# Loading the projection, router, base and expert weights, and splitting the first two, during the last attention groups instead of after the attention-to-FFN boundary

A Trainium2 kernel in raw Bass, reviewed for correctness before it was run.

## The reference

~~~python
import numpy as np
import jax
import jax.numpy as jnp
def _softmax(x, axis=-1):
    return jax.nn.softmax(x, axis=axis)
def _gelu(x):
    return jax.nn.gelu(x, approximate=True)
def _silu(x):
    return jax.nn.silu(x)
def _sigmoid(x):
    return jax.nn.sigmoid(x)
def _layernorm(x, axis=-1, eps=1e-05):
    m = jnp.mean(x, axis=axis, keepdims=True)
    v = jnp.var(x, axis=axis, keepdims=True)
    return (x - m) / jnp.sqrt(v + eps)
def _scatter_add(tgt, idx, src, axis=0):
    return tgt.at[idx].add(src)
def _segment_sum(src, seg, n):
    return jax.ops.segment_sum(src, seg, n)
kernel_name = 'mk_seq_postln_d1_jaxref_r8_20e676'
def setup_inputs(seed: int=0):
    np.random.seed(seed)
    _w = jnp.asarray
    def _L0_attn_setup():
        import jax, jax.numpy as jnp
        import numpy as np
        N_HEAD = 32
        ROPE_BASE = 10000.0
        def _rope_cos_sin(T, n_elem, dtype):
            theta = 1.0 / ROPE_BASE ** (jnp.arange(0, n_elem, 2, dtype=dtype) / n_elem)
            seq_idx = jnp.arange(T, dtype=dtype)
            idx_theta = jnp.outer(seq_idx, theta)
            idx_theta2 = jnp.concatenate([idx_theta, idx_theta], axis=-1)
            return (jnp.cos(idx_theta2), jnp.sin(idx_theta2))
        def _apply_rope(x, cos, sin):
            d2 = x.shape[-1] // 2
            rot = jnp.concatenate([-x[..., d2:], x[..., :d2]], axis=-1)
            return x * cos + rot * sin
        key = jax.random.key(seed)
        k1, k2, k3, k4 = jax.random.split(key, 4)
        B, T, C = (1, 256, 512)
        s_in = 1.0 / np.sqrt(C)
        return {'x': jax.random.normal(k1, (B, T, C), jnp.float32), 'w_attn': jax.random.normal(k2, (3 * C, C), jnp.float32) * s_in, 'w_proj': jax.random.normal(k3, (C, C), jnp.float32) * s_in, 'adapter_wte': jax.random.normal(k4, (10, C), jnp.float32), 'gating': jnp.ones((1,), jnp.float32)}
    _L0_attn_in = _L0_attn_setup()
    def _L0_ffn_setup():
        import jax, jax.numpy as jnp
        import numpy as np
        TOP_K = 2
        SCALING = 32.0 / 64.0
        key = jax.random.key(seed)
        ks = jax.random.split(key, 6)
        Bsz, S, Din, Dout, R, E = (4, 256, 512, 512, 64, 16)
        x = jax.random.normal(ks[0], (Bsz, S, Din), dtype=jnp.float32)
        base_w = jax.random.normal(ks[1], (Dout, Din), dtype=jnp.float32) * 0.02
        base_b = jax.random.normal(ks[2], (Dout,), dtype=jnp.float32) * 0.02
        A = jax.random.normal(ks[3], (R, Din), dtype=jnp.float32) * (1.0 / np.sqrt(Din))
        B = jax.random.normal(ks[4], (E, Dout, R), dtype=jnp.float32) * 0.02
        router_w = jax.random.normal(ks[5], (E, Din), dtype=jnp.float32) * 0.02
        return {'x': x, 'base_w': base_w, 'base_b': base_b, 'A': A, 'B': B, 'router_w': router_w}
    _L0_ffn_in = _L0_ffn_setup()
    _d = {'L0_attn_x': _L0_attn_in['x'], 'L0_attn_w_attn': _L0_attn_in['w_attn'], 'L0_attn_w_proj': _L0_attn_in['w_proj'], 'L0_attn_adapter_wte': _L0_attn_in['adapter_wte'], 'L0_attn_gating': _L0_attn_in['gating'], 'L0_ffn_base_w': _L0_ffn_in['base_w'], 'L0_ffn_base_b': _L0_ffn_in['base_b'], 'L0_ffn_A': _L0_ffn_in['A'], 'L0_ffn_B': _L0_ffn_in['B'], 'L0_ffn_router_w': _L0_ffn_in['router_w']}
    _x0 = _d['L0_attn_x']
    _d['L0_attn_x'] = jax.random.normal(jax.random.fold_in(jax.random.key(seed), 1), (2, 1024, 512), dtype=_x0.dtype)
    del _x0
    return _d
def reference(L0_attn_x, L0_attn_w_attn, L0_attn_w_proj, L0_attn_adapter_wte, L0_attn_gating, L0_ffn_base_w, L0_ffn_base_b, L0_ffn_A, L0_ffn_B, L0_ffn_router_w):
    def _L0_attn_ref(x, w_attn, w_proj, adapter_wte, gating):
        import jax, jax.numpy as jnp
        import numpy as np
        N_HEAD = 32
        ROPE_BASE = 10000.0
        def _rope_cos_sin(T, n_elem, dtype):
            theta = 1.0 / ROPE_BASE ** (jnp.arange(0, n_elem, 2, dtype=dtype) / n_elem)
            seq_idx = jnp.arange(T, dtype=dtype)
            idx_theta = jnp.outer(seq_idx, theta)
            idx_theta2 = jnp.concatenate([idx_theta, idx_theta], axis=-1)
            return (jnp.cos(idx_theta2), jnp.sin(idx_theta2))
        def _apply_rope(x, cos, sin):
            d2 = x.shape[-1] // 2
            rot = jnp.concatenate([-x[..., d2:], x[..., :d2]], axis=-1)
            return x * cos + rot * sin
        B, T, C = x.shape
        H = N_HEAD
        hd = C // H
        qkv = jnp.einsum('btc,oc->bto', x, w_attn)
        q, k, v = jnp.split(qkv, 3, axis=-1)
        q = q.reshape(B, T, H, hd).transpose(0, 2, 1, 3)
        k = k.reshape(B, T, H, hd).transpose(0, 2, 1, 3)
        v = v.reshape(B, T, H, hd).transpose(0, 2, 1, 3)
        cos, sin = _rope_cos_sin(T, hd, x.dtype)
        q = _apply_rope(q, cos, sin)
        k = _apply_rope(k, cos, sin)
        scores = jnp.einsum('bhqd,bhkd->bhqk', q, k) / jnp.sqrt(jnp.asarray(hd, x.dtype))
        causal = jnp.tril(jnp.ones((T, T), bool))
        scores = jnp.where(causal, scores, jnp.asarray(-jnp.inf, x.dtype))
        attn = jax.nn.softmax(scores, axis=-1)
        y = jnp.einsum('bhqk,bhkd->bhqd', attn, v)
        aT = adapter_wte.shape[0]
        prefix = adapter_wte[None]
        aqkv = jnp.einsum('btc,oc->bto', prefix, w_attn)
        _, ak, av = jnp.split(aqkv, 3, axis=-1)
        ak = ak.reshape(1, aT, H, hd).transpose(0, 2, 1, 3)
        av = av.reshape(1, aT, H, hd).transpose(0, 2, 1, 3)
        ascores = jnp.einsum('bhqd,xhkd->bhqk', q, ak) / jnp.sqrt(jnp.asarray(C, x.dtype))
        ascores = gating[0] * jax.nn.softmax(ascores.astype(jnp.float32), axis=-1).astype(q.dtype)
        y = y + jnp.einsum('bhqk,xhkd->bhqd', ascores, av)
        y = y.transpose(0, 2, 1, 3).reshape(B, T, C)
        return jnp.einsum('btc,oc->bto', y, w_proj)
    def _L0_ffn_ref(x, base_w, base_b, A, B, router_w):
        import jax, jax.numpy as jnp
        import numpy as np
        TOP_K = 2
        SCALING = 32.0 / 64.0
        base_out = jnp.einsum('bsi,oi->bso', x, base_w) + base_b
        res_hidden = jnp.einsum('bsi,ri->bsr', x, A)
        logits = jnp.einsum('bsi,ei->bse', x, router_w)
        probs = jax.nn.softmax(logits, axis=-1)
        topw, topi = jax.lax.top_k(probs, TOP_K)
        topw = topw / (jnp.sum(topw, axis=-1, keepdims=True) + 1e-06)
        num_experts = B.shape[0]
        combine = jnp.sum(jax.nn.one_hot(topi, num_experts, dtype=x.dtype) * topw[..., None], axis=-2)
        delta = jnp.einsum('bse,bsr,eor->bso', combine, res_hidden, B)
        return base_out + delta * SCALING
    x = L0_attn_x
    x = _layernorm(x + _L0_attn_ref(x, L0_attn_w_attn, L0_attn_w_proj, L0_attn_adapter_wte, L0_attn_gating), axis=-1)
    x = _layernorm(x + _L0_ffn_ref(x, L0_ffn_base_w, L0_ffn_base_b, L0_ffn_A, L0_ffn_B, L0_ffn_router_w), axis=-1)
    return x
_drawn_inputs = setup_inputs
def setup_inputs(seed=0):
    import zlib
    import numpy as np
    out = dict(_drawn_inputs(seed))
    spreads = {}
    factors = {'L0_ffn_base_b': 3.179}
    for name, (base, spread) in spreads.items():
        noise = np.random.default_rng([zlib.crc32(name.encode()), seed]).standard_normal(out[name].shape)
        drawn = base * np.exp(spread * noise) if base else spread * noise
        out[name] = jnp.asarray(drawn.astype(out[name].dtype))
    for name, factor in factors.items():
        out[name] = (out[name] * factor).astype(out[name].dtype)
    return out
~~~

## The kernel before

This version passed the check below.

Parts that the change does not touch are left out, as marked.

~~~python
from contextlib import ExitStack
import concourse.bass as bass
from concourse import mybir
F32 = mybir.dt.float32
F32R = mybir.dt.float32r
I32 = mybir.dt.int32
BF16 = mybir.dt.bfloat16
ALU = mybir.AluOpType
ACT = mybir.ActivationFunctionType
AX = mybir.AxisListType
NB, T, C, H = 2, 1024, 512, 32
HD = C // H
J = 10
E, R = 16, 64
P = 128
CC = C // P
TT = 512
NTT = T // TT
BANK = 512
HG = 4
GB = H // HG
G = NB * GB
QT = T // P
PARTS = 3
TERMS = [(0, 0), (0, 1), (0, 2), (1, 0), (1, 1), (2, 0)]
KR = len(TERMS) * HD
KX = KR + 2
NEG = -3.0e38
VW = 32
EPS = 1e-5
NEWTON = 3
NORM_STEPS = 4 + 3 * NEWTON
HEAD_START = {"yadd": ("gp", 2), "uf": ("pe", 4), "tm": ("ve", 8), "ro": ("ve", 2), "rem": ("gp", 2), "p3": ("gp", 2), "vr": ("act", 2),
              "asub": ("ve", 2), "xh": ("act", 2), "xl": ("ve", 2), "pst0": ("sp", 16), "pst1": ("sp", 16)}
MAX_BANKS = [
# ... lines 36 to 45 left out
NMB = len(MAX_BANKS)
NMX = HG * NMB
LEAD = NMB
NORM = [(0, 4), (4, 4)]
ROWS_LAG = 3
LAG = 2
NORM_STEP = 4
ORDER = [0, 7, 1, 6, 2, 5, 3, 4]
CHUNKS = [-(-(T - kb * P) // BANK) for kb in ORDER]
SCORE_BANKS = HG * sum(CHUNKS)
SCORE_BUFS, MAX_BUFS = 3, 3
assert SCORE_BANKS % SCORE_BUFS == 0
assert LAG == 2
LAST_TILE = [max((k for k in range(BANK // P * (n + 1))), key=ORDER.index) for n in range(T // BANK)]
assert ORDER[0] == 0
NORM_COLUMNS = 1200
BANK_EVERY = (HG * P * QT * (QT + 1) - len(NORM) * NORM_COLUMNS) // NMX
NTC = NB * QT
CW = [("w_projT", 0), ("base_wT", 0), ("arT", 0), ("B_T", 0), ("B_T", CC)]
def runs(pick):
    out, r = [], 0
    while r < len(TERMS):
        n = 1
        while r + n < len(TERMS) and TERMS[r + n][pick] == TERMS[r + n - 1][pick] + 1:
            n += 1
        out.append((r, n, TERMS[r][pick]))
        r += n
    return out
GROUP_LOADS = len(runs(0)) + len(runs(1))
class Group:
    def __init__(self, g, m, v):
        self.g, self.m, self.v, self.fixed = g, m, v, isinstance(g, int)
    def plus(self, n):
        return Group(self.g + n, (self.m + n) % 3, self.v + (self.m + n) // 3)
    def has(self, n):
        return not self.fixed or 0 <= self.g + n < G
def value_pieces(kb):
    return [(max(q0, kb * P), q0 + BANK) for q0 in range(0, T, BANK) if kb * P < q0 + BANK]
def items(gr):
    todo = ([(1, w) for w in range(LEAD, NMX)] if gr.has(1) else []) + ([(2, w) for w in range(LEAD)] if gr.has(2) else [])
    out, off, rows_in = [], 0, None
    def bank_items(n):
        nonlocal off, rows_in
        for _ in range(n):
            if rows_in == 0 or (rows_in is not None and not todo):
                out.append(("rows", 1, off))
                off += 1
                rows_in = None
            if not todo:
                return
            n_, w = todo.pop(0)
            out.append(("max", n_, w, off))
            off += 1
            if rows_in is not None:
                rows_in -= 1
            if (n_, w) == (1, NMX - 1):
# ... lines 102 to 104 left out
    for st in range(QT):
        back = -1 if st < LAG else 0
        kv = ORDER[(st - LAG) % QT]
        values = [("pv", back, kv) + v for v in value_pieces(kv)] if gr.has(back) else []
        chunks = HG * CHUNKS[st]
        for c in range(chunks):
            h, c0 = divmod(c, CHUNKS[st])
            work = [(("score", st, h, c0), min(BANK, T - ORDER[st] * P - c0 * BANK))]
            for n, v in enumerate(values):
                if c + 1 == -(-chunks * (n + 1) // (len(values) + 1)):
                    work.append((v, HG * (v[4] - v[3])))
# ... lines 116 to 134 left out
PRO = NMX + 1 + (LEAD if G > 1 else 0)
# ... lines 136 to 138 left out
STEADY = USE0[2] - USE0[1]
assert STEADY % MAX_BUFS == 0 and all(USE0[n + 1] - USE0[n] == STEADY for n in range(1, G - 2))
PSM_TOTAL = USE0[G] + len(NORM)
# ... lines 142 to 168 left out
def build(nc, d):
    with ExitStack() as ctx:
        def sem(name):
            return ctx.enter_context(nc.semaphore(name))
        def psum(name, cols, dt=F32):
            return ctx.enter_context(nc.psum_tensor(name, [P, cols], dt))
        def sb(stack, name, shape, dt=F32):
            return stack.enter_context(nc.sbuf_tensor(name, shape, dt))
        q_parts = nc.dram_tensor("q_parts", (NB * H, PARTS, HD, T), BF16, kind="Internal").ap()
        k_parts = nc.dram_tensor("k_parts", (NB * H, PARTS, HD, T), BF16, kind="Internal").ap()
# ... lines 179 to 256 left out
        def half(i, dt=None):
            return bank[i // 2][:, 512 * (i % 2):512 * (i % 2) + 512]
        def max_out(i):
            return half(SCORE_BUFS + i)
        block = ctx.enter_context(nc.Block())
        s = {}
        def at(eng, name, value, apart=False):
            if isinstance(value, int) and value <= 0:
                return
            value = value + HEAD_START.get(name, (None, 0))[1]
            eng.wait_ge(S(name), value)
            if apart and not isinstance(value, int):
                eng.sem_inc(S("carrier"), 1)
        def give_head_start(eng, who):
# ... lines 271 to 273 left out
        def S(name):
            if name not in s:
                s[name] = sem(name)
            return s[name]
        def three(pe, out, lh, ll, rh, rl, first, last):
            pe.matmul(out, lh, rh, start=first, stop=False)
            pe.matmul(out, ll, rh, start=False, stop=False)
            return pe.matmul(out, lh, rl, start=False, stop=last)
        NU = 4
        NV = 12
        TILES = NB * NTT
        xT_d = d["xT"].rearrange("(c p) t -> p c t", p=P)
        wT_d = d["w_attnT"].rearrange("(c p) n -> p c n", p=P)
        y_flat = y_all[:].rearrange("p g q n -> p (g q n)")
        v_flat = v_all[:].rearrange("p g q n -> p (g q n)")
        wst = [v_flat[:, i * CC * C:(i + 1) * CC * C].rearrange("p (c n) -> p c n", c=CC) for i in range(2)]
        def cw_dst(n):
            return [(wph[:], wpl[:], C), (wfh[:], wfl[:], C), (arh[:], arl[:], R + E),
                    (wbh[:, 0:CC], wbl[:, 0:CC], C), (wbh[:, CC:], wbl[:, CC:], C)][n]
        w_raw = y_flat[:, 0:CC * 3 * C].rearrange("p (c n) -> p c n", c=CC)
        @block.sync
        def _(sp):
            give_head_start(sp, "sp")
            for i in range(3):
                sp.dma_start(w_raw[:, :, i * C:(i + 1) * C], wT_d[:, :, i * C:(i + 1) * C]).then_inc(S(f"w{i}_ld"), 16)
                if i == 0:
                    sp.dma_start(at_raw[:], d["adapterT"].rearrange("(c p) j -> p c j", p=P)).then_inc(S("c_ld"), 16)
                    sp.dma_start(cs[:], d["cos_sin"]).then_inc(S("c_ld"), 16)
                    sp.dma_start(ident[:], d["ident"]).then_inc(S("c_ld"), 16)
                    sp.dma_start(akm[:], d["akm"]).then_inc(S("c_ld"), 16)
                    sp.dma_start(avm[:], d["avm"]).then_inc(S("c_ld"), 16)
                    sp.dma_start(cmask[:], d["cmask"]).then_inc(S("c_ld"), 16)
                    sp.dma_start(gate[:], d["gating"].partition_broadcast(P)).then_inc(S("c_ld"), 16)
            def load_x(b, u, tau):
# ... lines 308 to 320 left out
            def load_group(gr):
                if not (gr.fixed and gr.g < 3):
                    at(sp, "sc", SCORE_BANKS * (gr.g - 2))
                for dst, src, pick in ((qs[gr.m], q_parts, 0), (ks[gr.m], k_parts, 1)):
                    for r, n, p0 in runs(pick):
                        sp.dma_start(dst[HD * r:HD * (r + n), :, :],
                                     src[bass.ds(gr.g * HG, HG), p0:p0 + n].rearrange("h s d t -> (s d) h t")
                                     ).then_inc(S(f"grp{gr.m}"), 16)
            def load_first():
# ... lines 330 to 342 left out
                    else:
                        load_x(NB - 1 - b, 0, tau + 1)
                        for j in range(NU):
                            if (b, j) == (NB - 1, NU - 1):
                                load_first()
                            store_unit(b, u, tau, j)
            def store_max(gr, use):
                at(sp, "mr", use + 1)
                sp.dma_start(qs[gr.m][KR:KX].rearrange("s h (q t) -> s (h q) t", t=P), mrow[gr.m][:]
                             ).then_inc(S(f"mrow{gr.m}"), 16)
            at(sp, "vf", NV * TILES)
            load_group(Group(1, 1, 0))
            for n in range(2):
                at(sp, f"pst{n}", 16 * 6 * TILES * 2)
            sp.nop().then_inc(S("boundary_b"), 1)
            def sp_group(gr):
                if gr.has(2):
                    load_group(gr.plus(2))
                for it in items(gr)[0]:
                    if it[0] == "rows":
                        store_max(gr.plus(1), use_of(gr, it[2])[0])
            store_max(Group(0, 0, 0), NMX)
            drive(sp, sp_group)
            at(sp, "boundary_c", 4)
            sp.dma_start(bias[:], d["base_b"].partition_broadcast(P)).then_inc(S("cc_ld"), 16)
            sp.dma_start(rev[:], d["rev"]).then_inc(S("cc_ld"), 16)
            for n, (name, k0) in enumerate(CW):
                if n >= 2:
                    at(sp, "cwh", n - 1)
                    at(sp, "cwl", n - 1)
                src = d[name].rearrange("(c p) n -> p c n", p=P)[:, k0:k0 + CC]
                sp.dma_start(wst[n % 2][:, :, 0:cw_dst(n)[2]], src).then_inc(S(f"cw{n % 2}_ld"), 16)
            x_d, o_d = d["x"], d["out"]
            def load_xin(t, m):
                at(sp, "x1", t - 1)
                sp.dma_start(xin[m][:], x_d[bass.ds(t * P, P), :]).then_inc(S(f"xin{m}"), 16)
            def store_out(t, m):
                at(sp, "fin", t + 1)
                sp.dma_start(o_d[bass.ds(t * P, P), :], outb[m][:]).then_inc(S(f"ost{m}"), 16)
            load_xin(0, 0)
            def sp_c(j, m):
                if not isinstance(j, int) or j + 1 < NTC:
                    load_xin(j + 1, 1 - m)
                if not isinstance(j, int) or j >= 2:
                    store_out(j - 2, m)
            drive_tiles(sp, sp_c)
            for m in range(2):
                at(sp, f"ost{m}", 16 * NTC // 2)
        @block.gpsimd
        def _(gp):
            give_head_start(gp, "gp")
            def remainders(tau, j):
                n = 4 * tau + j
                at(gp, "p1", n + 1)
                at(gp, "p3", n)
                gp.tensor_tensor(rem[:], rope[j % 2][:], part[j % 2][:, 0], ALU.subtract).then_inc(S("rem"), 1)
                at(gp, "p2", n + 1)
                at(gp, "rem", n + 1)
                gp.tensor_tensor(part[j % 2][:, 2], rem[:], part[j % 2][:, 1], ALU.subtract).then_inc(S("p3"), 1)
            with gp.Fori(0, NB) as b:
                for u in range(NTT):
# ... lines 404 to 408 left out
            for i in range(3):
                gp.memset(vb[i][:, :, :, HD:HD + 1], 1.0).then_inc(S("vset"), 1)
                gp.memset(vb[i][:, :, :, HD + 1:VW], 0.0).then_inc(S("vset"), 1)
            for i in range(3):
                at(gp, "vset", 6 + i)
# ... lines 414 to 420 left out
            def gp_group(gr):
                for st, kb in enumerate(ORDER):
                    i = st - NORM_STEP - 1
                    if 0 <= i < len(NORM) and gr.has(-1):
# ... lines 425 to 455 left out
        def _(act):
            give_head_start(act, "act")
            for i in range(3):
                at(act, f"w{i}_ld", 16)
                act.copy(wh[:, :, i * C:(i + 1) * C], w_raw[:, :, i * C:(i + 1) * C]).then_inc(S("wh"), 1)
                if i == 0:
                    at(act, "c_ld", 16 * 7)
                    act.copy(ath[:].rearrange("p c (h j) -> p c h j", j=J),
                             at_raw[:].unsqueeze(2).to_broadcast([P, CC, 8, J])).then_inc(S("ath"), 1)
            def x_high(tau, m):
                for hf in range(2):
                    at(act, "x_ld", 16 * (2 * tau + hf + 1))
                    at(act, "uf", NU * (tau - 1))
                    act.copy(xh[m][:, 2 * hf:2 * hf + 2], xs[:]).then_inc(S("xh"), 1)
            def first(tau, j):
                n = 4 * tau + j
                at(act, "ro", n + 1)
                at(act, f"pst{j % 2}", 16 * 6 * (2 * tau + j // 2))
                act.copy(part[j % 2][:, 0], rope[j % 2][:]).then_inc(S("p1"), 1)
            def second(tau, j):
                at(act, "rem", 4 * tau + j + 1)
                act.copy(part[j % 2][:, 1], rem[:]).then_inc(S("p2"), 1)
            def evac(tau, w, out, src):
                at(act, "vf", NV * tau + w + 1)
                act.copy(out, src).then_inc(S("vr"), 1)
            def exp_a(tau, a_):
                m = 4 * tau + a_
# ... lines 483 to 485 left out
            with act.Fori(0, NB) as b:
                for u in range(NTT):
# ... lines 488 to 496 left out
                    second(tau, 0)
                    evac(tau, 1, v_out(1), vb_(1).rearrange("p (g n) -> p g n", g=GB))
                    first(tau, 1)
                    evac(tau, 2, v_out(2), vb_(2).rearrange("p (g n) -> p g n", g=GB))
                    evac(tau, 3, v_out(3), vb_(3).rearrange("p (g n) -> p g n", g=GB))
                    second(tau, 1)
                    for a_ in range(4):
# ... lines 504 to 507 left out
                    first(tau, 2)
                    evac(tau, 6, y_out(0), vb_(6).rearrange("p (g n) -> p g n", g=GB))
                    evac(tau, 7, y_out(1), vb_(7).rearrange("p (g n) -> p g n", g=GB))
                    second(tau, 2)
                    evac(tau, 8, pat[0][:], vb_(8)[0:80].rearrange("p (g n) -> p g n", g=4))
                    evac(tau, 9, pat[1][:], vb_(9)[0:80].rearrange("p (g n) -> p g n", g=4))
                    first(tau, 3)
                    evac(tau, 10, y_out(2), vb_(10).rearrange("p (g n) -> p g n", g=GB))
                    evac(tau, 11, y_out(3), vb_(11).rearrange("p (g n) -> p g n", g=GB))
                    second(tau, 3)
            at(act, "p2", 4 * TILES)
            act.nop().then_inc(S("boundary_b"), 1)
            at(act, "boundary_b", 5)
            def build_v(gr):
                if not (gr.fixed and gr.g < 3):
                    at(act, "pv", QT * (gr.g - 2))
                act.copy(vb[gr.m][:, :, :, 0:HD],
                         v_all[:, bass.ds(gr.g, 1)].rearrange("p a q (h e) -> p (a q) h e", e=HD)).then_inc(S("vb"), 1)
            def evac_y(gr, i):
                at(act, "pv", QT * (gr.g + 1) - 1 + i)
                if gr.has(-1):
                    at(act, "mf", norm_end(gr))
                act.copy(yts[:, i * BANK:(i + 1) * BANK], bank[3][:, i * BANK:(i + 1) * BANK]).then_inc(S("yts"), 1)
            def act_group(gr):
                for st, kb in enumerate(ORDER):
                    n = QT * gr.g + st
                    if not (gr.fixed and n < 3):
                        at(act, "pv", n - 2)
                    for h in range(HG):
                        for n, bk, c0, w in score_chunks(gr, st, h):
                            at(act, "sc", n + 1)
                            act.activation(pt[(QT * gr.m + st) % 3][:, h, kb * P + c0:kb * P + c0 + w], half(bk)[:, 0:w],
                                           ACT.Exp, scale=float(HD) ** -0.5).then_inc(S("ex"), 1)
                        if st < LAG and h == HG - 1 and gr.has(-1):
                            evac_y(gr.plus(-1), st)
                    if st == 3 and gr.has(1):
                        build_v(gr.plus(1))
            build_v(Group(0, 0, 0))
            drive(act, act_group)
            for i in range(2):
                evac_y(Group(G - 1, (G - 1) % 3, (G - 1) // 3), i)
            at(act, "yts", 2 * G)
            act.nop().then_inc(S("boundary_c"), 1)
            at(act, "boundary_c", 4)
            for n, (name, k0) in enumerate(CW):
                hi, lo, w = cw_dst(n)
                at(act, f"cw{n % 2}_ld", 16 * (n // 2 + 1))
                act.copy(hi, wst[n % 2][:, :, 0:w]).then_inc(S("cwh"), 1)
            def tile_y(t, m):
                at(act, "ty", t - 1)
                bb, qt = t >> 3, t & 7
                if not isinstance(t, int):
                    bb = nc.s_assert_within(bb, 0, NB - 1, skip_runtime_bounds_check_because="t < NB * QT")
                act.copy(ytile[m][:].rearrange("p (g n) -> p g n", g=GB),
                         y_all[:, bass.ds(bb * GB, GB), bass.ds(qt, 1), :].rearrange("p g a n -> p g (a n)")
                         ).then_inc(S("yt"), 1)
            def hi_x(t, m):
                at(act, "tx", t + 1)
                act.copy(xth[m][:].rearrange("p c n -> p (c n)"), half(0)).then_inc(S("xth"), 1)
            def hi_g(t):
                at(act, "tg", t + 1)
                act.copy(gth[:].rearrange("p c n -> p (c n)"), bank[3][:]).then_inc(S("gth"), 1)
            def router_exp(t, m):
                at(act, "nmax", t + 1)
                act.copy(hr[m][:], half(3)[:, 0:R]).then_inc(S("hr"), 1)
                act.activation(ex[m][:], half(3)[:, R:R + E], ACT.Exp, bias=sm[:, 8 + 2 * m:9 + 2 * m], scale=1.0,
                               accum_out=sm[:, 9 + 2 * m:10 + 2 * m]).then_inc(S("rex"), 1)
            def hi_y(t, m):
                at(act, "ty", t + 1)
                act.copy(yth[m][:].rearrange("p c n -> p (c n)"), half(1)).then_inc(S("yth"), 1)
            tile_y(0, 0)
            hi_y(0, 0)
            def act_c(j, m):
                sure = not isinstance(j, int)
                if sure or j + 1 < NTC:
                    tile_y(j + 1, 1 - m)
                if sure or 1 <= j <= NTC:
                    hi_x(j - 1, 1 - m)
                if sure or 2 <= j:
                    hi_g(j - 2)
                if sure or 1 <= j <= NTC:
                    router_exp(j - 1, 1 - m)
                if sure or j + 1 < NTC:
                    hi_y(j + 1, 1 - m)
            drive_tiles(act, act_c)
        @block.vector
        def _(ve):
            give_head_start(ve, "ve")
            for i in range(3):
                at(ve, "wh", i + 1)
                ve.tensor_tensor(wl[:, :, i * C:(i + 1) * C], w_raw[:, :, i * C:(i + 1) * C],
                                 wh[:, :, i * C:(i + 1) * C], ALU.subtract).then_inc(S("wl"), 1)
                if i == 0:
                    at(ve, "ath", 1)
                    ve.tensor_tensor(atl[:].rearrange("p c (h j) -> p c h j", j=J),
                                     at_raw[:].unsqueeze(2).to_broadcast([P, CC, 8, J]),
                                     ath[:].rearrange("p c (h j) -> p c h j", j=J), ALU.subtract).then_inc(S("atl"), 1)
                    ve.tensor_copy(identb[:], ident[:]).then_inc(S("idb"), 1)
            def x_low(tau, m):
                for hf in range(2):
                    at(ve, "xh", 2 * tau + hf + 1)
                    ve.tensor_tensor(xl[m][:, 2 * hf:2 * hf + 2], xs[:], xh[m][:, 2 * hf:2 * hf + 2],
                                     ALU.subtract).then_inc(S("xl"), 1)
            x_low(0, 0)
            at(ve, "akf", 1)
# ... lines 613 to 643 left out
            def soft_a(tau, a_):
# ... lines 645 to 649 left out
                ve.tensor_tensor(asb[a_ % 2][:], sc, asum[:, 0].unsqueeze(2).to_broadcast([P, H, J]),
                                 ALU.subtract).then_inc(S("asub"), 1)
                at(ve, "aex", m + 1)
                ve.tensor_reduce(asum[:, 1], asb[a_ % 2][:], AX.X, ALU.add).then_inc(S("ad"), 1)
# ... lines 654 to 677 left out
            def max_bank(gr, w, use, bk):
# ... lines 679 to 682 left out
                for qt, k0, nk in pieces:
# ... lines 684 to 688 left out
                    if dg:
                        blk = src[:, col + full * P:col + nk * P]
                        last = ve.tensor_tensor_reduce(blk, blk, cmask[:], 1.0, NEG, ALU.add, ALU.max, mx[m][:, 0, h, qt:qt + 1])
                    col += nk * P
                last.then_inc(S("mr"), 1)
            def max_rows(gr, use):
# ... lines 695 to 701 left out
                ve.scalar_tensor_tensor(out=mneg[:, 1], in0=mall[:], scalar=-1.0, in1=mneg[:, 0],
                                        op0=ALU.mult, op1=ALU.subtract).then_inc(S("mn"), 1)
            def copy_rows(gr, use, bk):
                at(ve, "mf", use + 1)
                ve.tensor_copy(mrow[gr.m][:], max_out(bk).bitcast(BF16)[0:2 * HG * QT, 0:P]).then_inc(S("mr"), 1)
            def normalise(gr, i, use, bk):
                q0, nq = NORM[i]
                at(ve, "mf", use + 1)
                src = max_out(bk)[:, 0:nq * P].rearrange("p (q h e) -> p q h e", q=nq, h=HG)
                k = len(NORM) * gr.g + i
                ve.reciprocal(rden[:, q0:q0 + nq], src[:, :, :, HD:HD + 1].rearrange("p q h e -> p q (h e)")
                              ).then_inc(S("nm"), 1)
                at(ve, "nm", k + 1)
                at(ve, "yadd", k - len(NORM) + 1)
                ve.tensor_tensor(ynew[:, q0:q0 + nq], src[:, :, :, 0:HD],
                                 rden[:, q0:q0 + nq].unsqueeze(3).to_broadcast([P, nq, HG, HD]), ALU.mult).then_inc(S("mr"), 1)
            def ve_group(gr):
                for it in items(gr)[0]:
                    if it[0] == "max":
                        max_bank(gr.plus(it[1]), it[2], *use_of(gr, it[3]))
                    elif it[0] == "calc":
                        max_rows(gr.plus(1), use_of(gr, it[2])[0])
                    elif it[0] == "rows":
                        copy_rows(gr.plus(1), *use_of(gr, it[2]))
                    elif it[0] == "norm":
                        normalise(gr.plus(-1), it[1], *use_of(gr, it[2]))
            g0, g1, gz = Group(0, 0, 0), Group(1, 1, 0), Group(G - 1, (G - 1) % 3, (G - 1) // 3)
            for w in range(NMX):
                max_bank(g0, w, w, w % MAX_BUFS)
            max_rows(g0, NMX)
            copy_rows(g0, NMX, NMX % MAX_BUFS)
            for w in range(LEAD):
                max_bank(g1, w, NMX + 1 + w, (NMX + 1 + w) % MAX_BUFS)
            drive(ve, ve_group)
            for i in range(len(NORM)):
                normalise(gz, i, USE0[G] + i, (USE0[G] + i) % MAX_BUFS)
            at(ve, "mr", PSM_TOTAL)
            ve.nop().then_inc(S("boundary_c"), 1)
            at(ve, "boundary_c", 4)
            for n, (name, k0) in enumerate(CW):
                hi, lo, w = cw_dst(n)
                at(ve, "cwh", n + 1)
                ve.tensor_tensor(lo, wst[n % 2][:, :, 0:w], hi, ALU.subtract).then_inc(S("cwl"), 1)
            at(ve, "cc_ld", 32)
            def lo_y(t, m):
                at(ve, "yth", t + 1)
                ve.tensor_tensor(ytl[m][:].rearrange("p c n -> p (c n)"), half(1), yth[m][:].rearrange("p c n -> p (c n)"),
                                 ALU.subtract).then_inc(S("ytl"), 1)
            def lo_x(t, m):
                at(ve, "xth", t + 1)
                ve.tensor_tensor(xtl[m][:].rearrange("p c n -> p (c n)"), half(0), xth[m][:].rearrange("p c n -> p (c n)"),
                                 ALU.subtract).then_inc(S("xtl"), 1)
            def lo_g(t):
                at(ve, "gth", t + 1)
                ve.tensor_tensor(gtl[:].rearrange("p c n -> p (c n)"), bank[3][:], gth[:].rearrange("p c n -> p (c n)"),
                                 ALU.subtract).then_inc(S("gtl"), 1)
            def norm_to(t, src, out, o, name, done):
                k = [NORM_STEPS * t]
                def link(ins):
# ... lines 761 to 763 left out
                v, y, u = (sm[:, o + 12 + i:o + 13 + i] for i in range(3))
                link(ve.bn_stats(sm[:, o:o + 6], src))
                link(ve.bn_aggr(sm[:, o + 10:o + 12], sm[:, o:o + 6]))
                link(ve.tensor_scalar(v, sm[:, o + 11:o + 12], EPS, None, ALU.add))
                link(ve.tensor_scalar(y.bitcast(I32), v.bitcast(I32), -0.5, float(0x5F3759DF), ALU.mult, ALU.add))
                for _ in range(NEWTON):
                    link(ve.scalar_tensor_tensor(out=u, in0=y, scalar=v, in1=y, op0=ALU.mult, op1=ALU.mult))
                    link(ve.tensor_scalar(u, u, -0.5, 1.5, ALU.mult, ALU.add))
                    link(ve.tensor_tensor(y, y, u, ALU.mult))
                ve.tensor_scalar(out, src, sm[:, o + 10:o + 11], y, ALU.subtract, ALU.mult).then_inc(S(done), 1)
            def ln1(t, m):
                at(ve, "proj", t + 1)
                at(ve, f"xin{m}", 16 * ((t >> 1) + 1) if not isinstance(t, int) else 16 * (t // 2 + 1))
                at(ve, "xb", t - 1)
                at(ve, "tx", t - 1)
# ... lines 779 to 781 left out
            def route(t, m):
# ... lines 783 to 799 left out
                sync()
                link(ve.scalar_tensor_tensor(out=rt[:, 0], in0=e_, scalar=big[:, 0:1], in1=rev[:],
                                             op0=ALU.is_equal, op1=ALU.mult))
                sync()
# ... lines 804 to 808 left out
                sync()
                link(ve.scalar_tensor_tensor(out=rt[:, 3], in0=rt[:, 2], scalar=big[:, 1:2], in1=rev[:],
                                             op0=ALU.is_equal, op1=ALU.mult))
                sync()
# ... lines 813 to 823 left out
                link(ve.reciprocal(sm[:, 68:69], sm[:, 67:68]))
                sync()
                at(ve, "g", t - 1)
                ve.tensor_scalar(comb[m][:], rt[:, 5], sm[:, 68:69], 0.5, ALU.mult, ALU.mult).then_inc(S("comb"), 1)
                if isinstance(t, int):
                    assert step[0] == 13 * (t + 1)
            def ln2(t, m):
                at(ve, "ff", t + 1)
                at(ve, "xb", t + 1)
                ve.tensor_tensor(xb[m][:], xb[m][:], half(4 + m), ALU.add).then_inc(S("fs"), 1)
                at(ve, "fs", t + 1)
                if not (isinstance(t, int) and t < 2):
                    at(ve, f"ost{m}", 16 * (t >> 1))
                norm_to(t, xb[m][:], outb[m][:], 32, "n2", "fin")
            lo_y(0, 0)
            def ve_c(j, m):
                sure = not isinstance(j, int)
                if sure or 1 <= j <= NTC:
                    lo_x(j - 1, 1 - m)
                if sure or j >= 2:
                    lo_g(j - 2)
                if sure or j < NTC:
                    ln1(j, m)
                if sure or 1 <= j <= NTC:
                    route(j - 1, 1 - m)
                if sure or j + 1 < NTC:
                    lo_y(j + 1, 1 - m)
                if sure or j >= 2:
                    ln2(j - 2, m)
            drive_tiles(ve, ve_c)
        @block.tensor
        def _(pe):
            give_head_start(pe, "pe")
            at(pe, "atl", 1)
            for i, (w0, bk) in enumerate(((1, 6), (2, 7))):
                at(pe, "wl", w0 + 1)
                for c_ in range(CC):
# ... lines 861 to 867 left out
            def unit_half(tau, m, j, hf):
# ... lines 869 to 875 left out
                if hf == 1:
                    last.then_inc(S("uf"), 1)
                return last
            def v_use(tau, w):
                at(pe, "vr", NV * tau + w - 1)
                return half(4 + w % 2)
            def values(tau, m, a_):
                out = v_use(tau, a_)
# ... lines 884 to 973 left out
            def weighted(gr, kb, q0, q1):
                st = ORDER.index(kb)
                if st == 0 and q0 == 0:
                    at(pe, "vb", gr.g + 1)
                if st == 0:
                    at(pe, "yts", 2 * gr.g - 1 + q0 // BANK)
                if q0 == kb * P:
                    at(pe, "dg", QT * gr.g + st + 1)
                src = pt[(QT * gr.m + st) % 3]
                for h in range(HG):
                    last = pe.matmul(bank[3][VW * h:VW * h + VW, q0:q1], vb[gr.m][:, kb, h, :],
                                     src[:, h, q0:q1], start=(st == 0), stop=(kb == LAST_TILE[q0 // BANK]))
                if q1 == T:
                    last.then_inc(S("pv"), 1)
# ... lines 988 to 1000 left out
            for w in range(NMX):
                max_scores(g0, w, w, w % MAX_BUFS)
            trans_rows(g0, NMX, NMX % MAX_BUFS)
            for w in range(LEAD):
                max_scores(g1, w, NMX + 1 + w, (NMX + 1 + w) % MAX_BUFS)
            at(pe, "vset", 9)
            drive(pe, pe_group)
            for kb in ORDER[QT - LAG:]:
                for piece in value_pieces(kb):
                    weighted(gz, kb, *piece)
            for i in range(len(NORM)):
                trans_out(gz, i, USE0[G] + i, (USE0[G] + i) % MAX_BUFS)
            at(pe, "mf", PSM_TOTAL)
            pe.nop().then_inc(S("boundary_c"), 1)
            at(pe, "boundary_c", 4)
            at(pe, "cwl", len(CW))
            def t_y(t, m):
                at(pe, "yt", t + 1)
                at(pe, "ytl", t)
                for c_ in range(CC):
                    last = pe.transpose(half(1)[:, c_ * P:(c_ + 1) * P], ytile[m][:, c_ * P:(c_ + 1) * P], ident[:])
                last.then_inc(S("ty"), 1)
            def proj(t, m):
                at(pe, "ytl", t + 1)
                at(pe, "xs_", t)
                for c_ in range(CC):
                    last = three(pe, half(2), yth[m][:, c_], ytl[m][:, c_], wph[:, c_], wpl[:, c_], c_ == 0, c_ == CC - 1)
                last.then_inc(S("proj"), 1)
            def t_x(t, m):
                at(pe, "x1", t + 1)
                at(pe, "xtl", t)
                for c_ in range(CC):
                    last = pe.transpose(half(0)[:, c_ * P:(c_ + 1) * P], x1[m][:, c_ * P:(c_ + 1) * P], ident[:])
                last.then_inc(S("tx"), 1)
            def t_g(t, m):
                at(pe, "g", t + 1)
                at(pe, "gtl", t)
                gf = gbuf[m][:].rearrange("p e r -> p (e r)")
                for c_ in range(8):
                    last = pe.transpose(bank[3][:, c_ * P:(c_ + 1) * P], gf[:, c_ * P:(c_ + 1) * P], ident[:])
                last.then_inc(S("tg"), 1)
            def ar(t, m):
                at(pe, "xtl", t + 1)
                at(pe, "rex", t)
                at(pe, "hr", t)
                for c_ in range(CC):
                    last = three(pe, half(3)[:, 0:R + E], xth[m][:, c_], xtl[m][:, c_], arh[:, c_], arl[:, c_],
                                 c_ == 0, c_ == CC - 1)
                last.then_inc(S("ar"), 1)
            def base(t, m):
                at(pe, "fs", t - 1)
                for c_ in range(CC):
                    three(pe, half(4 + m), xth[m][:, c_], xtl[m][:, c_], wfh[:, c_], wfl[:, c_], c_ == 0, False)
            def delta(t, m):
                at(pe, "gtl", t + 1)
                for c_ in range(8):
                    last = three(pe, half(4 + m), gth[:, c_], gtl[:, c_], wbh[:, c_], wbl[:, c_], False, c_ == 7)
                last.then_inc(S("ff"), 1)
            t_y(0, 0)
            def pe_c(j, m):
                sure = not isinstance(j, int)
                if sure or 1 <= j <= NTC:
                    t_x(j - 1, 1 - m)
                if sure or j < NTC:
                    proj(j, m)
                if sure or j >= 2:
                    t_g(j - 2, m)
                if sure or 1 <= j <= NTC:
                    ar(j - 1, 1 - m)
                    base(j - 1, 1 - m)
                if sure or j + 1 < NTC:
                    t_y(j + 1, 1 - m)
                if sure or j >= 2:
                    delta(j - 2, m)
            drive_tiles(pe, pe_c)
def constants():
# ... lines 1077 to 1081 left out
    a = np.arange(8 * J)
    return {
        "cos_sin": np.ascontiguousarray(cs[:, :, p % 8].transpose(2, 0, 1)),
        "ident": np.eye(P, dtype=np.float32),
        "akm": (p[:, None] // 8 == np.arange(16)).astype(np.float32),
        "avm": (a[:, None] // J == np.arange(8)).astype(np.float32),
        "cmask": np.where(p[None, :] <= p[:, None], 0.0, NEG).astype(np.float32),
        "rev": np.ascontiguousarray(np.broadcast_to(np.arange(E, 0, -1, dtype=np.float32), (P, E))),
    }
def kernel(L0_attn_x, L0_attn_w_attn, L0_attn_w_proj, L0_attn_adapter_wte, L0_attn_gating, L0_ffn_base_w,
# ... lines 1092 to 1098 left out
    arrays = {
        "x": x,
        "xT": x.T,
        "w_attnT": np.concatenate([qk, w[2 * C:]]).T,
        "w_projT": np.asarray(L0_attn_w_proj).T,
        "adapterT": np.asarray(L0_attn_adapter_wte).T,
        "gating": np.asarray(L0_attn_gating),
# ... lines 1106 to 1113 left out
    d = {k: nc.dram_tensor("in_" + k, v.shape, mybir.dt.from_np(v.dtype), kind="ExternalInput").ap() for k, v in arrays.items()}
    d["out"] = nc.dram_tensor("out", (NB * T, C), F32, kind="ExternalOutput").ap()
# ... lines 1116 to 1119 left out
~~~

## The change

The start of the last phase used to stall while five weight matrices passed through two staging buffers and were split into high and low parts. The change gives every weight its own staging area and semaphore: four quarters of `v_all`, each free once its value groups have been copied out, plus `ar_raw` for the small router matrix. The DMAs start in the last two attention groups. The first two weights are split inside the last group, and the others just before their first use. The tensor engine then waits per weight instead of for all five.

~~~diff
--- before.py
+++ after.py
@@ -60,9 +60,10 @@
 assert ORDER[0] == 0
 NORM_COLUMNS = 1200
 BANK_EVERY = (HG * P * QT * (QT + 1) - len(NORM) * NORM_COLUMNS) // NMX
 NTC = NB * QT
-CW = [("w_projT", 0), ("base_wT", 0), ("arT", 0), ("B_T", 0), ("B_T", CC)]
+CW = [("w_projT", 0), ("arT", 0), ("base_wT", 0), ("B_T", 0), ("B_T", CC)]
+EARLY = 2
 def runs(pick):
     out, r = [], 0
     while r < len(TERMS):
         n = 1
@@ -285,12 +286,19 @@
         xT_d = d["xT"].rearrange("(c p) t -> p c t", p=P)
         wT_d = d["w_attnT"].rearrange("(c p) n -> p c n", p=P)
         y_flat = y_all[:].rearrange("p g q n -> p (g q n)")
         v_flat = v_all[:].rearrange("p g q n -> p (g q n)")
-        wst = [v_flat[:, i * CC * C:(i + 1) * CC * C].rearrange("p (c n) -> p c n", c=CC) for i in range(2)]
+        wst = [v_flat[:, i * CC * C:(i + 1) * CC * C].rearrange("p (c n) -> p c n", c=CC) for i in range(4)]
+        wst.insert(1, ar_raw[:])
         def cw_dst(n):
-            return [(wph[:], wpl[:], C), (wfh[:], wfl[:], C), (arh[:], arl[:], R + E),
-                    (wbh[:, 0:CC], wbl[:, 0:CC], C), (wbh[:, CC:], wbl[:, CC:], C)][n]
+            return [(wph[:], wpl[:]), (arh[:], arl[:]), (wfh[:], wfl[:]),
+                    (wbh[:, 0:CC], wbl[:, 0:CC]), (wbh[:, CC:], wbl[:, CC:])][n]
+        def split_high(act, n):
+            at(act, f"cw{n}_ld", 16)
+            act.copy(cw_dst(n)[0], wst[n]).then_inc(S("cwh"), 1)
+        def split_low(ve, n):
+            at(ve, "cwh", n + 1)
+            ve.tensor_tensor(cw_dst(n)[1], wst[n], cw_dst(n)[0], ALU.subtract).then_inc(S("cwl"), 1)
         w_raw = y_flat[:, 0:CC * 3 * C].rearrange("p (c n) -> p c n", c=CC)
         @block.sync
         def _(sp):
             give_head_start(sp, "sp")
@@ -354,25 +362,30 @@
             load_group(Group(1, 1, 0))
             for n in range(2):
                 at(sp, f"pst{n}", 16 * 6 * TILES * 2)
             sp.nop().then_inc(S("boundary_b"), 1)
+            def load_weight(n):
+                name, k0 = CW[n]
+                sp.dma_start(wst[n], d[name].rearrange("(c p) n -> p c n", p=P)[:, k0:k0 + CC]).then_inc(S(f"cw{n}_ld"), 16)
             def sp_group(gr):
                 if gr.has(2):
                     load_group(gr.plus(2))
+                if gr.fixed and gr.g == G - 2:
+                    at(sp, "vb", GB)
+                    for n in range(3):
+                        load_weight(n)
+                    sp.dma_start(rev[:], d["rev"]).then_inc(S("cc_ld"), 16)
+                if gr.fixed and gr.g == G - 1:
+                    at(sp, "vb", G)
+                    for n in (3, 4):
+                        load_weight(n)
                 for it in items(gr)[0]:
                     if it[0] == "rows":
                         store_max(gr.plus(1), use_of(gr, it[2])[0])
             store_max(Group(0, 0, 0), NMX)
             drive(sp, sp_group)
             at(sp, "boundary_c", 4)
             sp.dma_start(bias[:], d["base_b"].partition_broadcast(P)).then_inc(S("cc_ld"), 16)
-            sp.dma_start(rev[:], d["rev"]).then_inc(S("cc_ld"), 16)
-            for n, (name, k0) in enumerate(CW):
-                if n >= 2:
-                    at(sp, "cwh", n - 1)
-                    at(sp, "cwl", n - 1)
-                src = d[name].rearrange("(c p) n -> p c n", p=P)[:, k0:k0 + CC]
-                sp.dma_start(wst[n % 2][:, :, 0:cw_dst(n)[2]], src).then_inc(S(f"cw{n % 2}_ld"), 16)
             x_d, o_d = d["x"], d["out"]
             def load_xin(t, m):
                 at(sp, "x1", t - 1)
                 sp.dma_start(xin[m][:], x_d[bass.ds(t * P, P), :]).then_inc(S(f"xin{m}"), 16)
@@ -541,19 +554,17 @@
                         if st < LAG and h == HG - 1 and gr.has(-1):
                             evac_y(gr.plus(-1), st)
                     if st == 3 and gr.has(1):
                         build_v(gr.plus(1))
+                    if st in (3, 5) and not gr.has(1):
+                        split_high(act, (st - 3) // 2)
             build_v(Group(0, 0, 0))
             drive(act, act_group)
             for i in range(2):
                 evac_y(Group(G - 1, (G - 1) % 3, (G - 1) // 3), i)
             at(act, "yts", 2 * G)
             act.nop().then_inc(S("boundary_c"), 1)
             at(act, "boundary_c", 4)
-            for n, (name, k0) in enumerate(CW):
-                hi, lo, w = cw_dst(n)
-                at(act, f"cw{n % 2}_ld", 16 * (n // 2 + 1))
-                act.copy(hi, wst[n % 2][:, :, 0:w]).then_inc(S("cwh"), 1)
             def tile_y(t, m):
                 at(act, "ty", t - 1)
                 bb, qt = t >> 3, t & 7
                 if not isinstance(t, int):
@@ -576,10 +587,14 @@
                 at(act, "ty", t + 1)
                 act.copy(yth[m][:].rearrange("p c n -> p (c n)"), half(1)).then_inc(S("yth"), 1)
             tile_y(0, 0)
             hi_y(0, 0)
+            split_high(act, 2)
             def act_c(j, m):
                 sure = not isinstance(j, int)
+                if not sure and j == 1:
+                    split_high(act, 3)
+                    split_high(act, 4)
                 if sure or j + 1 < NTC:
                     tile_y(j + 1, 1 - m)
                 if sure or 1 <= j <= NTC:
                     hi_x(j - 1, 1 - m)
@@ -732,18 +747,15 @@
             copy_rows(g0, NMX, NMX % MAX_BUFS)
             for w in range(LEAD):
                 max_bank(g1, w, NMX + 1 + w, (NMX + 1 + w) % MAX_BUFS)
             drive(ve, ve_group)
+            for n in range(EARLY):
+                split_low(ve, n)
             for i in range(len(NORM)):
                 normalise(gz, i, USE0[G] + i, (USE0[G] + i) % MAX_BUFS)
             at(ve, "mr", PSM_TOTAL)
             ve.nop().then_inc(S("boundary_c"), 1)
             at(ve, "boundary_c", 4)
-            for n, (name, k0) in enumerate(CW):
-                hi, lo, w = cw_dst(n)
-                at(ve, "cwh", n + 1)
-                ve.tensor_tensor(lo, wst[n % 2][:, :, 0:w], hi, ALU.subtract).then_inc(S("cwl"), 1)
-            at(ve, "cc_ld", 32)
             def lo_y(t, m):
                 at(ve, "yth", t + 1)
                 ve.tensor_tensor(ytl[m][:].rearrange("p c n -> p (c n)"), half(1), yth[m][:].rearrange("p c n -> p (c n)"),
                                  ALU.subtract).then_inc(S("ytl"), 1)
@@ -835,10 +847,15 @@
                 if not (isinstance(t, int) and t < 2):
                     at(ve, f"ost{m}", 16 * (t >> 1))
                 norm_to(t, xb[m][:], outb[m][:], 32, "n2", "fin")
             lo_y(0, 0)
+            split_low(ve, 2)
+            at(ve, "cc_ld", 32)
             def ve_c(j, m):
                 sure = not isinstance(j, int)
+                if not sure and j == 1:
+                    split_low(ve, 3)
+                    split_low(ve, 4)
                 if sure or 1 <= j <= NTC:
                     lo_x(j - 1, 1 - m)
                 if sure or j >= 2:
                     lo_g(j - 2)
@@ -1012,9 +1029,8 @@
                 trans_out(gz, i, USE0[G] + i, (USE0[G] + i) % MAX_BUFS)
             at(pe, "mf", PSM_TOTAL)
             pe.nop().then_inc(S("boundary_c"), 1)
             at(pe, "boundary_c", 4)
-            at(pe, "cwl", len(CW))
             def t_y(t, m):
                 at(pe, "yt", t + 1)
                 at(pe, "ytl", t)
                 for c_ in range(CC):
@@ -1022,8 +1038,9 @@
                 last.then_inc(S("ty"), 1)
             def proj(t, m):
                 at(pe, "ytl", t + 1)
                 at(pe, "xs_", t)
+                at(pe, "cwl", 1)
                 for c_ in range(CC):
                     last = three(pe, half(2), yth[m][:, c_], ytl[m][:, c_], wph[:, c_], wpl[:, c_], c_ == 0, c_ == CC - 1)
                 last.then_inc(S("proj"), 1)
             def t_x(t, m):
@@ -1042,18 +1059,21 @@
             def ar(t, m):
                 at(pe, "xtl", t + 1)
                 at(pe, "rex", t)
                 at(pe, "hr", t)
+                at(pe, "cwl", 2)
                 for c_ in range(CC):
                     last = three(pe, half(3)[:, 0:R + E], xth[m][:, c_], xtl[m][:, c_], arh[:, c_], arl[:, c_],
                                  c_ == 0, c_ == CC - 1)
                 last.then_inc(S("ar"), 1)
             def base(t, m):
                 at(pe, "fs", t - 1)
+                at(pe, "cwl", 3)
                 for c_ in range(CC):
                     three(pe, half(4 + m), xth[m][:, c_], xtl[m][:, c_], wfh[:, c_], wfl[:, c_], c_ == 0, False)
             def delta(t, m):
                 at(pe, "gtl", t + 1)
+                at(pe, "cwl", 5)
                 for c_ in range(8):
                     last = three(pe, half(4 + m), gth[:, c_], gtl[:, c_], wbh[:, c_], wbl[:, c_], False, c_ == 7)
                 last.then_inc(S("ff"), 1)
             t_y(0, 0)
~~~

## The check

The check is the build for the chip, then a run in the instruction-level simulator with its race detector on. The run must end, and the outputs must be finite and agree with the reference within bounds. The ways it can end:

A. it passes
B. a data race: two accesses to the same memory (SBUF, PSUM or DRAM) that nothing orders, a PSUM bank conflict among them
C. a semaphore race: a wait that different increments can meet, or an increment or clear that is not ordered with a wait and can change what the wait sees
D. deadlock or hang: instructions wait on each other for ever, whether the build finds the cycle, the simulator stops, or the run times out
E. NaN or inf turns up in an output or on the way
F. wrong values: finite, but they differ from the reference by more than the check allows
G. a read of memory that was never written or still holds another tile's data, or an access out of bounds
H. the build refuses the kernel: no space, an operand or instruction that the hardware rules do not allow, or a check of the builder such as low-precision accumulation
I. the chip stops the program with an error

## The review, before the run

**Staging over `v_all`.** `v_flat` has 16 groups × 8 × 64 = 8192 columns per partition. Each slot takes CC*C = 2048 columns, which is four groups.
- After `wst.insert(1, ar_raw[:])`, w_proj covers groups 0–3, base covers 4–7, and the two B halves cover 8–11 and 12–15.
- In the attention phase the shown reader of `v_all` is `build_v`, which increments "vb" once per group in order.
- `at(sp, "vb", GB)` means vb ≥ 8, so groups 0–7 are read before slots 0 and 2 are overwritten.
- `at(sp, "vb", G)` means vb ≥ 16, so everything is read before slots 3 and 4 are overwritten.
- `build_v` of group 15 may overlap the first loads, but it touches other columns.
- No slot is reused, so dropping the old cwh/cwl back-pressure on SP is safe.

**Which trips run the new code.** Group 14 has no group+2 and group 15 has no group+1, so neither can sit in the symbolic loop. `gr.fixed and gr.g == G - 2`, its twin and `not gr.has(1)` each fire exactly once. In the tile loop `j >= 2` guards real work, so j = 1 must be a Python integer in the prologue.

**Counts.**
- Each `cw{n}_ld` gets one DMA of 16 and one wait for 16. The Trainium skill's "DMA: Bandwidth & Descriptors" says only the full count means the data has landed, and one semaphore per load respects that.
- "cwh" rises on ACT in order 0, 1 (group 15, st 3 and 5), 2 (after `hi_y(0, 0)`), then 3 and 4 (start of j = 1).
- "cwl" follows in the same order on VE.
- PE waits 1 for `proj`, 2 for `ar`, 3 for `base` and 5 for `delta`. These match the new CW order and `cw_dst`.
- "cc_ld" gets rev early and bias late. The shown wait is still for the sum, 32, and stands before `ln1(0)`.

**Deadlock.**
- VE stops at `split_low(ve, 0)` and `split_low(ve, 1)` after its last group. It waits for ACT at st 5 of group 15.
- ACT there needs scores, "pv" and the cw loads. It does not need the final `normalise(gz, ...)`, which VE does afterwards. VE has already done group 14's normalisation in `drive`.
- SP waits only on vb, and ACT produces that in groups 0–14.
- In the last phase, `proj(0)` needs cwl ≥ 1, already reached. `base(0)` at j = 1 needs `split_low(2)`, which follows `lo_y(0, 0)`. `delta(0)` at j = 2 needs the splits made at the start of j = 1. No cycle appears.

**Ordering of the split results.** PE reads the high part that ACT wrote. The chain ACT → cwh → VE → cwl → PE orders it. Splits 2–4 still write their destinations only after `boundary_c`.

**Shapes and numerics.** The loads are [P, 4, 512], or [P, 4, 80] for arT. The arithmetic and its order are the same as before, and no PSUM use changes.

**Least trusted: buffers whose allocations are not shown.**
- `ar_raw` appears nowhere in the visible old code, and the diff adds no declaration. It must already exist in the omitted allocation lines, or the build stops there.
- `wph`, `wpl`, `arh`, `arl`, `ar_raw` and `rev` are now written before `boundary_c`. `sb(stack, ...)` allows phase-scoped memory that overlaps. If any of them shares bytes with `qs`, `ks`, `pt`, `vb` or `yts`, group 15 would race.
- The edit itself suggests the layout was consulted. `rev` moves early while `bias` stays behind the boundary. The base and B splits also stay behind it, although base's raw data arrives with the first two loads.
- Overlap with first-phase buffers would be harmless. ACT passes `at(act, "boundary_b", 5)`, SP inherits that through vb, and VE inherits it through cwh.

Every suspicion in the visible code closes. The two open ones rest on the omitted allocation lines.

A 0.63, B 0.13, C 0.02, D 0.03, E 0.01, F 0.03, G 0.02, H 0.12, I 0.01

Forecast: A.

## The result

The version passed the check.

## Which parts matter

Each of these was run through the same check:

- the change without its part at lines 358 to 374 (from `def sp_group(gr):`) of the kernel before: was refused by the build ("IndexError: tuple index out of range /   line 1131, in kernel: build(nc, d) /   line 302, in build: @block.sync")
- the change without its part at lines 545 to 582 (from `build_v(Group(0, 0, 0))`) of the kernel before: was refused by the build ("ValueError: not enough values to unpack (expected 3, got 2) /   line 1134, in kernel: build(nc, d) /   line 468, in build: @block.scalar")

## Why

The review's account of the ordering stands. The full version ran to its end with the race detector on, and its values agreed with the reference.

**Staging over `v_all`.** One slot is CC*C = 4 × 512 = 2048 columns, and one group takes 8 × 64 = 512, so a slot covers four groups. `wst.insert(1, ar_raw[:])` makes slots 0 and 2 cover groups 0–3 and 4–7, and slots 3 and 4 cover groups 8–11 and 12–15. `build_v` copies each group out and raises "vb" once: group 0 before `drive`, then groups 1 to 15 from trips 0 to 14, 16 in all. `at(sp, "vb", GB)` waits for 8, which is group 7, the last group under slot 2. `at(sp, "vb", G)` waits for 16, which is group 15, the last under slot 4. A wait of 7 would not by itself order the base load after `build_v` of group 7. SP's earlier wait on "sc" for the load of group 15 seems to order it anyway, since PE's `weighted` passes its own "vb" wait for group 12 before the last scores of that group (not run).

**Increments and waits.** "cwh" and "cwl" are plain counters, so the order of the splits carries their meaning. Splits 0 and 1 run at `st` 3 and 5 of the last group, split 2 follows `hi_y(0, 0)`, and splits 3 and 4 open tile j = 1. VE waits for `n + 1` in the same order. PE's 1, 2, 3 and 5 then name w_proj, arT, base and both halves of B. `delta` reads all of `wbh` and `wbl`, so a wait for 4 would not by itself cover the second low half. The "gtl" wait beside it may cover it as well, since VE runs `lo_g(0)` after both splits (not run). `CW`, `wst` and `cw_dst` were all put in the new order together.

**Trips.** The guards rest on groups 14 and 15 and tile 1 being plain integers. Had tile 1 been symbolic, splits 3 and 4 would not exist, and `at(pe, "cwl", 5)` would have waited for ever. The run ended, so they were emitted.

**No cycle at the last group.** On ACT, `split_high(act, 0)` and `split_high(act, 1)` stand inside group 15. On VE, `split_low` for n = 0 and 1 stands after `drive(ve, ve_group)`, so after every item of group 15, which include group 14's `normalise`. VE therefore waits for ACT with nothing of group 15's items left to give. The final `normalise(gz, ...)` comes after the splits on VE, and the visible ACT code at `st` 3 and 5 does not wait for it. Putting the two splits before `drive` would stop VE before it serves any trip of `drive`, while ACT must pass those trips to reach its split (not run).

In the last phase, `lo_y(0, 0)` stands before `split_low(ve, 2)`, so PE gets the "ytl" that `proj(0)` waits for; of the weight splits `proj(0)` needs cwl ≥ 1. `base(0)` falls at j = 1 and `delta(0)` at j = 2, each after its split.

**Overwriting inputs of a split.** Each slot is loaded once, so removing SP's waits on "cwh" and "cwl" leaves no reuse to guard.

**The runs with a part left out.** Both stopped in the build, and for the same kind of reason. `cw_dst` now returns pairs, while the old SP code takes `cw_dst(n)[2]` ("tuple index out of range") and the old ACT code unpacks `hi, lo, w` ("not enough values to unpack (expected 3, got 2)"). They show that the SP and ACT parts must change together with `cw_dst`. They say nothing about any single wait.

**Not settled.** No run removed or lowered one wait, so which are strictly needed is argued from the code alone. That the early destinations and `ar_raw` do not collide with attention buffers rests on the detector's pass. No timing is shown, so the gain in speed is unknown.

## On a chip

The simulator pass leaves open whether moving the weight loads into the last two attention groups saves time on a chip; nothing shown measures it. For the order of the data, the code waits for the full 16 on each `cw{n}_ld` and for the full 32 on "cc_ld", and the Trainium skill's "DMA: Bandwidth & Descriptors" states that only the full count means the bytes have landed.

## The review in hindsight

The forecast of A was right. The deciding step was to divide `v_flat` into slots of four groups and match them with "vb" ≥ 8 and "vb" ≥ 16. Next to it stood the count of "cwl" against the four PE waits under the new order of `CW`. The argument that tile 1 must be an integer, because `j >= 2` guards real work, also closed the worst hang.

The doubts about `ar_raw` and about phase-scoped memory were fair, and the pass answers both: the build accepted the name, and the detector reported no race.

Two gaps are real. "SP waits only on vb" leaves out `store_max`, which waits on "mr". The deadlock paragraph also lists what ACT needs as "scores, "pv" and the cw loads" and does not follow "pv" further. PE's `weighted` waits on "dg", and `gp_group` has its own work for group 14 at `i = st - NORM_STEP - 1`. The lines that raise "dg" are left out; if GpSimd raises it, GpSimd belongs in the chain too. What would then close it is the remark that VE finishes group 14's normalisation before its splits, which the review made without drawing that link.

## What to carry to other kernels

When loads are moved forward into a buffer that another phase still reads, work out which of that phase's units each new slot covers, and check that the wait counts the last reader of that slot. When one wait for everything becomes a wait per item on a shared counter, check that the producers run in exactly the order the thresholds assume. When a helper's return shape changes, every caller that relies on the old shape must change with it; here both runs that kept an old caller were refused by the build.
